# A change to a kernel

A Trainium2 kernel in raw Bass. Each change is traced through the code before it is run; then its result is given, and at the end why.

## The inputs

The reference program's inputs, by name, type and shape:

~~~text
L0_attn_a_x: float32 [4, 1024, 128]
L0_attn_a_v_w: float32 [128, 128]
L0_attn_a_v_b: float32 [128]
L0_attn_a_out_w: float32 [128, 128]
L0_attn_a_out_b: float32 [128]
L0_attn_a_qmod_w: float32 [128, 16]
L0_attn_a_qmod_b: float32 [16]
L0_attn_a_kmod_w: float32 [128, 16]
L0_attn_a_kmod_b: float32 [16]
L0_attn_a_gate_w: float32 [128, 256]
L0_attn_a_gate_b: float32 [256]
L0_attn_a_mod_w: float32 [128, 128]
L0_attn_a_mod_b: float32 [128]
L0_attn_a_mod_basis: float32 [8, 16, 16]
L0_attn_a_freqs: float32 [16, 16, 8, 2]
L0_attn_a_amps: float32 [16, 16, 8]
L0_attn_a_phases: float32 [16, 16, 8]
L0_attn_a_cq_w: float32 [128, 128]
L0_attn_a_ck_w: float32 [128, 128]
L0_attn_a_ffn_w1: float32 [128, 512]
L0_attn_a_ffn_b1: float32 [512]
L0_attn_a_ffn_w2: float32 [512, 128]
L0_attn_a_ffn_b2: float32 [128]
L0_attn_a_ln1_g: float32 [128]
L0_attn_a_ln1_b: float32 [128]
L0_attn_a_ln2_g: float32 [128]
L0_attn_a_ln2_b: float32 [128]
L0_attn_b_W_qkv: float32 [128, 3072]
L0_attn_b_W_f: float32 [64, 64]
L0_attn_b_b_f: float32 [64]
L0_attn_b_W_out: float32 [1024, 128]
L0_attn_b_b_out: float32 [128]
L0_ffn_gate_w: float32 [8, 128]
L0_ffn_lb_bias: float32 [8]
L0_ffn_w1: float32 [8, 128, 128]
L0_ffn_w2: float32 [8, 128, 128]
L0_ffn_cfc: float32 [128, 128]
L0_ffn_cproj: float32 [128, 128]
L1_attn_a_W_DQ: float32 [128, 32]
L1_attn_a_W_UQ: float32 [32, 128]
L1_attn_a_W_QR: float32 [32, 64]
L1_attn_a_W_DKV: float32 [128, 32]
L1_attn_a_W_UK: float32 [32, 128]
L1_attn_a_W_UV: float32 [32, 128]
L1_attn_a_W_KR: float32 [128, 4]
L1_attn_a_W_O: float32 [128, 128]
L1_attn_b_Wq: float32 [128, 1024]
L1_attn_b_Wkv: float32 [128, 128]
L1_attn_b_Wout: float32 [1024, 128]
L1_attn_b_bout: float32 [128]
L1_attn_b_rel_emb: float32 [32, 16]
L1_ffn_gate_w: float32 [8, 128]
L1_ffn_gate_b: float32 [8]
L1_ffn_rms_w: float32 [8]
L1_ffn_w1: float32 [8, 128, 256]
L1_ffn_b1: float32 [8, 256]
L1_ffn_w2: float32 [8, 256, 128]
L1_ffn_b2: float32 [8, 128]
~~~

## The kernel

This version passes the check below. Parts that the changes do not touch are left out, as marked.

~~~python
import math
from contextlib import ExitStack
import concourse.bass as bass
from concourse import mybir
F32 = mybir.dt.float32
BF16 = mybir.dt.bfloat16
I32 = mybir.dt.int32
ALU = mybir.AluOpType
ACT = mybir.ActivationFunctionType
AX = mybir.AxisListType
BATCH, SEQ, DIM = 4, 1024, 128
TOKENS = BATCH * SEQ
P = 128
# ... lines 14 to 20 left out
        self.eng, self.sem, self.per_turn, self.base, self.k = eng, sem, per_turn, turn * per_turn, 0
# ... lines 22 to 34 left out
    def sem(name):
        taken.append(nc.alloc_semaphore(f"{tag}_{name}"))
        return taken[-1]
# ... lines 38 to 76 left out
def load_l0_ffn(sp, D, C):
    E = 8
    for dst, src in ((C["l0_w1"][:, 0:E, :], D["L0_ffn_w1T"].rearrange("e d h -> d e h")), (C["l0_w1"][:, E, :], D["L0_ffn_cfcT"]),
# ... lines 80 to 82 left out
        sp.dma_start(dst, src).then_inc(C["ffn_in"], 16)
def load_l1_ffn(sp, D, C):
    E = 8
    for dst, src in ((C["l1_w1"][:], D["L1_ffn_w1"].rearrange("e d h -> d e h")),
# ... lines 87 to 90 left out
        sp.dma_start(dst, src).then_inc(C["ffn1_in"], 16)
def l1_ffn(nc, D, x, C, tag, out=None):
# ... lines 93 to 95 left out
    LAG, RING = 2, 4
    with ExitStack() as ctx:
        def sb(name, shape, dt=F32):
            return ctx.enter_context(nc.sbuf_tensor(f"{tag}_{name}", shape, dt))
        def pb(name, shape, dt=F32):
            return ctx.enter_context(nc.psum_tensor(f"{tag}_{name}", shape, dt))
        sem = semaphores(nc, ctx, tag)
        S = ln_scratch(sb)
# ... lines 104 to 259 left out
def l0_ffn(nc, D, x, C, tag, we_dram, ahead=None):
    E = 8
    HT = E + 1
    RING, LAG, XR = 4, 3, 3
    N = GROUPS * HT
    with ExitStack() as ctx:
        def sb(name, shape, dt=F32):
            return ctx.enter_context(nc.sbuf_tensor(f"{tag}_{name}", shape, dt))
        def pb(name, shape, dt=F32):
            return ctx.enter_context(nc.psum_tensor(f"{tag}_{name}", shape, dt))
        sem = semaphores(nc, ctx, tag)
        S = ln_scratch(sb)
# ... lines 272 to 503 left out
def l0_attn_b(nc, D, x, C, W, tag):
    HEADS, HD = 16, 64
# ... lines 506 to 508 left out
    RING = 4
    HALVES = SEQ // GROUP
    with ExitStack() as ctx:
        def sb(name, shape, dt=F32):
            return ctx.enter_context(nc.sbuf_tensor(f"{tag}_{name}", shape, dt))
        def pb(name, shape, dt=F32):
            return ctx.enter_context(nc.psum_tensor(f"{tag}_{name}", shape, dt))
        sem = semaphores(nc, ctx, tag)
        S = ln_scratch(sb)
        wq, wk = sb("wq", [P, INNER]), sb("wk", [P, INNER])
        wvo = sb("wvo", [P, HEADS, DIM])
        ones, eps = sb("ones", [P, 1]), sb("eps", [P, 1])
# ... lines 521 to 545 left out
        def _(pool):
            nc.gpsimd.memset(ksd[:], 0.0).then_inc(setup, 1)
            nc.gpsimd.memset(ones[:], 1.0).then_inc(setup, 1)
# ... lines 549 to 580 left out
        def _(dve):
# ... lines 582 to 601 left out
            def take_key_sums(b):
                dve.wait_ge(ks_done, b + 1)
                for t4 in range(2):
                    for e in range(2):
                        lo = e * HD
                        ins = nc.vector.tensor_copy(ksd[lo:lo + HD, t4 * 4:t4 * 4 + 4, 2 * t4 + e],
                                                    pY[lo:lo + HD, t4 * 4:t4 * 4 + 4])
# ... lines 609 to 661 left out
        def _(act):
# ... lines 663 to 665 left out
            def key_relu(b, tb, i):
                act.wait_ge(k_raw, b * 2 * TB + 2 * tb + i + 1)
                ks = kr[:, tb % RING, i * GROUP:(i + 1) * GROUP]
                nc.scalar.activation(ks, ks, ACT.Relu).then_inc(k_ready, 1)
# ... lines 670 to 703 left out
        def _(pe):
# ... lines 705 to 739 left out
            def key_sums(b):
# ... lines 741 to 743 left out
                for t in range(PAIRS):
                    ins = nc.tensor.matmul(pY[:, t:t + 1], ksum[:, t * P:(t + 1) * P], ones[:], start=True, stop=True)
# ... lines 746 to 830 left out
def load_l0_attn_b(sp, D, C, W):
    for dst, src in ((W["wf"][:], D["L0_attn_b_W_f"]),
# ... lines 833 to 839 left out
        sp.dma_start(dst, src).then_inc(C["l0b_in"], 16)
RUNS = ((0, 3), (3, 2), (5, 1))
def send_parts(sp, dram, b, rows, part, par, cols, repeat, sent):
    for p, (pos, n) in enumerate(RUNS):
        src = part[rows, par, p:p + 1, :].broadcast_to([rows.stop - rows.start, n, GROUP]) if repeat else part[rows, par, 0:n, :]
        sp.dma_start(dram[bass.ds(b, 1), pos:pos + n, :, cols].rearrange("o s p t -> p (o s) t"), src).then_inc(sent, 16)
def attention_rows(nc, C, tag, hd, q_stacks, k_stacks, products, table, v_at, out_dram=None, columns=None):
    HEADS = 64
    U = SEQ // P
    BLOCK = [(U // 2 + u) % U for u in range(U)]
    with ExitStack() as ctx:
        def sb(name, shape, dt=F32):
            return ctx.enter_context(nc.sbuf_tensor(f"{tag}_{name}", shape, dt))
        def pb(name, shape, dt=F32):
            return ctx.enter_context(nc.psum_tensor(f"{tag}_{name}", shape, dt))
        sem = semaphores(nc, ctx, tag)
        qs = [sb(f"qs{i}", [s["rows"], 2, SEQ], BF16) for i, s in enumerate(q_stacks)]
        ks = [s["resident"] if "resident" in s else sb(f"ks{i}", [s["rows"], 2, SEQ], BF16) for i, s in enumerate(k_stacks)]
# ... lines 858 to 870 left out
        ones_set, o_out, col_sent = sem("ones_set"), sem("o_out"), [sem("col_sent0"), sem("col_sent1")]
        const_in, loaded, v_ready = sem("const_in"), [sem("loaded0"), sem("loaded1")], sem("v_ready")
# ... lines 873 to 877 left out
        for u in range(U):
            first_chunk.append(len(chunks))
            for lo in range(0, width[u], GROUP):
                chunks.append((u, lo, min(GROUP, width[u] - lo)))
        by_act = {(0, 0), (1, 0), (2, 0), (3, 0), (7, 0)}
        NC = len(chunks)
        owner = ["act" if (u, lo) in by_act else "dve" for u, lo, _ in chunks]
# ... lines 885 to 895 left out
        for t, s in list(zip(qs, q_stacks)) + list(zip(ks, k_stacks)):
            for lo, n, src in s.get("consts", []):
                consts += [(t[lo:lo + n, i, :], src) for i in (0, 1)]
        @block.sync
        def _(sp):
            for dst, src in consts:
                sp.dma_start(dst, src).then_inc(const_in, 16)
            def load(bh, par):
                for t, s in list(zip(qs, q_stacks)) + list(zip(ks, k_stacks)):
                    for lo, n, src in s["loads"](bh) if "loads" in s else []:
                        sp.dma_start(t[lo:lo + n, par, :], src).then_inc(loaded[par], 16)
# ... lines 907 to 910 left out
            def store_columns(bh, par):
                sp.wait_ge(o_out, bh * 2 + 4)
                for dst, lo, hi in ((columns[0][bass.ds(bh * hd, hd), :], 0, hd), (columns[1][bass.ds(bh, 1), :], hd, vw)):
                    sp.dma_start(dst, co[lo:hi, par, :]).then_inc(col_sent[par], 16)
# ... lines 915 to 934 left out
        def _(pool):
            def v_copy(bh, par):
                nc.gpsimd.tensor_copy(vh[:, par, :, 0:hd], v_at(bh)).then_inc(v_ready, 1)
            if columns:
                nc.gpsimd.memset(vh[:], 1.0).then_inc(ones_set, 1)
                pool.wait_ge(ones_set, 1)
# ... lines 941 to 948 left out
        def _(pe):
            if consts:
                pe.wait_ge(const_in, 16 * len(consts))
# ... lines 952 to 955 left out
            def scores(bh, par, u, slot, free=None):
# ... lines 957 to 961 left out
                lo = BLOCK[u] * P
                for c in range(0, width[u], GROUP):
                    w = min(GROUP, width[u] - c)
                    for i, (q, k) in enumerate(products):
                        rhs = (ks[k][:, bass.ds(bh // 16 * SEQ + c, w)] if "resident" in k_stacks[k]
                               else ks[k][:, par, c:c + w])
                        ins = nc.tensor.matmul(pS[slot][:, c:c + w], qs[q][:, par, lo:lo + P], rhs,
                                               start=(i == 0), stop=(i == len(products) - 1))
                ins.then_inc(s_done, 1)
            def turn(bh, u, n, first=False):
                pe.wait_ge(e_done, n + 1)
                for c, (cu, lo, w) in enumerate(chunks):
# ... lines 974 to 977 left out
                    for a in range(lo, lo + w, P):
                        ins = nc.tensor.transpose(pX[c % 2][:, a - lo:a - lo + P], sg[:, u % 4, a:a + P], C["ident"][:])
                    ins.then_inc(t_done, 1)
            def weigh_columns(bh, par, u):
                block = BLOCK[u]
                o = pO[block // 4][0:vw, block % 4 * P:(block % 4 + 1) * P]
                if u == 0:
                    pe.wait_ge(v_ready, bh + 1)
                if u % 4 == 0:
                    pe.wait_ge(o_out, bh * 2 + 1 + u // 4)
                for c, (cu, lo, w) in enumerate(chunks):
# ... lines 989 to 991 left out
                    for a in range(lo, lo + w, P):
# ... lines 993 to 995 left out
            def weigh(bh, par, u):
# ... lines 997 to 999 left out
                if u == 0:
                    pe.wait_ge(v_ready, bh + 1)
                    pe.wait_ge(norm_done, bh + 1)
                for c, (cu, lo, w) in enumerate(chunks):
# ... lines 1004 to 1006 left out
                    for a in range(lo, lo + w, P):
# ... lines 1008 to 1024 left out
        def copies(eng, name, bh, u, out_sem, copy):
            for c, (cu, lo, w) in enumerate(chunks):
                if cu == u and owner[c] == name:
                    eng.wait_ge(t_done, bh * NC + c + 1)
                    copy(pT[:, u % 2, lo:lo + w], pX[c % 2][:, 0:w]).then_inc(out_sem, 1)
# ... lines 1030 to 1044 left out
                                        pO[par][:, 0:U * hd].rearrange("p (u d) -> p u d", d=hd),
                                        bcast(rd[:], hd), ALU.mult).then_inc(norm_done, 1)
            if out_dram is not None:
                dve.sem_inc(sent, 16)
            dve.wait_ge(loaded[0], 16 * NL)
            add_min(0, 0, 0)
            add_min(0, 1, 1)
            copies(dve, "dve", 0, 0, x_dve, nc.vector.tensor_copy)
            with dve.Fori(0, HEADS // 2) as it:
                for s in range(2 * U):
                    n = it * (2 * U) + s
                    h2, u2 = place(s + 2)
                    if u2 == 0:
                        dve.wait_ge(loaded[h2 % 2], (it * 2 + h2 + (2 - h2 % 2)) * (8 * NL))
                    add_min(h2 % 2, u2, n + 2)
                    h1, u1 = place(s + 1)
                    copies(dve, "dve", it * 2 + h1, u1, x_dve, nc.vector.tensor_copy)
                    if s % U == U - 1 and not columns:
                        norm(it * 2 + s // U, s // U)
        @block.scalar
        def _(act):
            def exps(bh, par, u, n):
                act.wait_ge(m_done, n + 1)
                if u == 0 and not isinstance(bh, int) and not columns:
                    act.wait_ge(norm_done, bh + 1)
                w = width[u]
                sums = {} if columns else dict(accum_out=den[:, par, BLOCK[u]:BLOCK[u] + 1])
                nc.scalar.activation(sg[:, u % 4, 0:w], sg[:, u % 4, 0:w], ACT.Exp, bias=mn[:, u % 4:u % 4 + 1],
                                     scale=-1.0, **sums).then_inc(e_done, 1)
            def copy(dst, src):
                return nc.scalar.activation(dst, src, ACT.Copy)
            def out_columns(bh, par, bank, turn):
                act.wait_ge(pv_done, bh * U + (4 if bank else 8))
                if bank:
                    act.wait_ge(col_sent[par], (turn + 1) * 32)
                nc.scalar.activation(co[:, par, bank * GROUP:(bank + 1) * GROUP], pO[bank][0:vw, :], ACT.Copy).then_inc(o_out, 1)
            exps(0, 0, 0, 0)
            exps(0, 0, 1, 1)
            copies(act, "act", 0, 0, x_act, copy)
            with act.Fori(0, HEADS // 2) as it:
                for s in range(2 * U):
                    if columns and s in (5, 9, 13):
                        out_columns(it * 2 + (s - 2) // U, (s - 2) // U, s % U // 4, it)
                    h2, u2 = place(s + 2)
                    if columns:
                        exps(it * 2 + h2, h2 % 2, u2, it * (2 * U) + s + 2)
                    h1, u1 = place(s + 1)
                    copies(act, "act", it * 2 + h1, u1, x_act, copy)
                    if not columns:
                        exps(it * 2 + h2, h2 % 2, u2, it * (2 * U) + s + 2)
                if columns:
                    out_columns(it * 2 + 1, 1, 0, it)
# ... lines 1097 to 1103 stand in the diff
             ((1, 1, 384, 0), (3, 1, 128, 384)))
    DIAGONAL = {4: ((384, 128),), 5: ((256, 256),), 6: ((384, 128),), 7: ((128, 128), (384, 128)), 8: ((256, 256),)}
    TABLE_AT = (0, 128, 256, 384, 512, 640, 512, 768, 640)
    LAST_OF = (7, 8)
    NB = len(BANKS)
    STEPS = NB * QUAD
    N = QUADS * STEPS
    PAIR = [[(e, 0, 0)] if t == 0 else [(e, t, 0), (e, U - t, U - t)] for e in (0, 1) for t in range(4)] + [[(0, 4, 0), (1, 4, 4)]]
    TILES = [[(2 * pair + e, u, at) for e, u, at in tile] for pair in (0, 1) for tile in PAIR]
    NT = len(TILES)
    AHEAD = 20
    FILLS = [(0, t) for t in range(NT)]
    for quad in range(1, QUADS):
        FILLS += [(quad, 0), (quad, 1), (quad - 1, NT)] + [(quad, t) for t in range(2, NT)]
    FILLS.append((QUADS - 1, NT))
    TURN = {fill: w % 2 for w, fill in enumerate(FILLS)}
    ADDED = 3
    with ExitStack() as ctx:
        def sb(name, shape, dt=F32):
            return ctx.enter_context(nc.sbuf_tensor(f"{tag}_{name}", shape, dt))
        def pb(name, shape, dt=F32):
            return ctx.enter_context(nc.psum_tensor(f"{tag}_{name}", shape, dt))
        sem = semaphores(nc, ctx, tag)
        qs, ks = sb("qs", [ALL, SLOTS, QUAD, SEQ], BF16), sb("ks", [ALL, SLOTS, QUAD, SEQ], BF16)
        et = sb("et", [P, 2, QUAD, SEQ + P])
        vh = sb("vh", [P, 2, QUAD, U, 32])
        e = sb("e", [P, E_SLOTS, GROUP])
        co = sb("co", [P, 2, 2, GROUP])
        mask = sb("mask", [P, 2 * P], BF16)
        low1 = sb("low1", [P, NT, U])
        low2 = sb("low2", [P, QUAD, U])
        rest = sb("rest", [QUAD * U, P])
        mp = sb("mp", [QUAD * U, 2, 3, P], BF16)
# ... lines 1137 to 1143 stand in the diff
        hi_ready, rest_ready, mid_ready, rows_ready, rows_out = (sem(n) for n in
            ("hi_ready", "rest_ready", "mid_ready", "rows_ready", "rows_out"))
        s2_done, e_done, multiplied, added, f_done, pv_done, o_out = (sem(n) for n in
            ("s2_done", "e_done", "multiplied", "added", "f_done", "pv_done", "o_out"))
        NL = 2 * QUAD + 2
        block = ctx.enter_context(nc.Block())
# ... lines 1150 to 1156 stand in the diff
                if quad >= SLOTS:
                    sp.wait_ge(s2_done, (quad - SLOTS + 1) * STEPS)
                h0 = quad % QUAD * QUAD
                for dst, dots, singles, lo in ((qs, qd, qm, 48), (ks, kd, km, 51)):
                    for j in range(QUAD):
                        h = h0 + j
                        sp.dma_start(dst[0:48, slot, j, :], dots[b:b + 1, :, h * HD:(h + 1) * HD, :].rearrange("o s c t -> (o s) c t")
                                     ).then_inc(stack_in[slot], 16)
                    sp.dma_start(dst[lo:lo + 3, slot], singles[b, :, h0:h0 + QUAD, :]).then_inc(stack_in[slot], 16)
            def load_table(quad):
                par = quad % 2
                if quad >= 2:
                    sp.wait_ge(multiplied, (quad - 1) * NB * ADDED)
                    sp.wait_ge(added, (quad - 1) * NB)
                for at, first, w in ((0, 0, SEQ), (SEQ, SEQ - P, P)):
                    for kind, j, n in ((0, 0, ADDED), (1, ADDED, 1)):
                        sp.dma_start(et[:, par, j:j + n, at:at + w],
                                     bass.AP(table.tensor, (kind * HEADS + quad * QUAD + j) * (SEQ + P) + first,
                                             [[1, P], [SEQ + P, n], [1, w]])).then_inc(et_in[par], 16)
            def send_rows(quad):
                sp.wait_ge(rows_ready, quad + 1)
                sp.dma_start(rows[quad % 2].rearrange("p (q t) -> q p t", t=P), mp[:, quad % 2]).then_inc(rows_out, 16)
# ... lines 1179 to 1185 stand in the diff
                for j in range(QUAD):
                    bh = quad * QUAD + j
                    for dst, lo, n in ((cx[bh * HD:(bh + 1) * HD, :], 0, HD), (den[bh:bh + 1, :], HD, 1)):
                        sp.dma_start(dst, co[j * 32 + lo:j * 32 + lo + n, par].rearrange("p a t -> p (a t)")).then_inc(sent[par], 16)
            load_stack(0)
            load_table(0)
            load_stack(1)
            send_rows(0)
            load_stack(2)
            load_table(1)
            for quad in range(QUADS):
                if quad:
                    if quad + 2 < QUADS:
                        load_stack(quad + 2)
                    if quad + 1 < QUADS:
                        load_table(quad + 1)
                    store(quad - 1)
                if quad + 1 < QUADS:
                    send_rows(quad + 1)
            store(QUADS - 1)
            for par in (0, 1):
                sp.wait_ge(sent[par], QUADS // 2 * 2 * QUAD * 16)
        def table_of(eng, n, src):
            quad, s = n // STEPS, n % STEPS
            if s < QUAD:
                eng.wait_ge(et_in[quad % 2], 64 * (quad // 2 + 1))
            t, at = et[:, quad % 2, s % QUAD, :], TABLE_AT[s // QUAD]
            if s // QUAD == 7:
                return src.rearrange("p (a t) -> p a t", a=2), t[:, at:at + 256].unsqueeze(1).broadcast_to([P, 2, 256])
            return src, t[:, at:at + GROUP]
        @block.gpsimd
        def _(pool):
            nc.gpsimd.memset(vh[:], 1.0).then_inc(ones_set, 1)
            for n in range(N):
                g, j = n // QUAD, n % QUAD
                if j != ADDED:
                    pool.wait_ge(e_done, g * ADDED + j + 1)
                    es, t = table_of(pool, n, e[:, n % E_SLOTS, :])
                    nc.gpsimd.tensor_tensor(es, es, t, ALU.mult).then_inc(multiplied, 1)
        @block.tensor
        def _(pe):
            def first_pass(quad, t):
                slot = quad % SLOTS
                if t == 0:
                    pe.wait_ge(stack_in[slot], 16 * NL * (quad // SLOTS + 1))
                tile_free(quad, t)
                bank = pP[TURN[quad, t]]
                started = set()
                for j, u, at in TILES[t]:
                    c, end = at * P, (at + U - u) * P
                    k = 0
                    while c < end:
                        to = min(end, (c // GROUP + 1) * GROUP)
                        nc.tensor.matmul(bank[:, c:to], qs[0:ROWS, slot, j, u * P:(u + 1) * P], ks[0:ROWS, slot, j, k:k + to - c],
                                         start=(c // GROUP not in started), stop=True, skip_group_check=True)
                        started.add(c // GROUP)
                        k += to - c
                        c = to
                for j, u, at in TILES[t]:
                    c = (at + U - u - 1) * P
                    ins = nc.tensor.matmul(bank[:, c:c + P], C["ident16"][:], mask[:, 0:P], start=False, stop=True, skip_group_check=True)
                ins.then_inc(p1_done, 1)
            def tile_free(quad, t):
                w = FILLS.index((quad, t))
                if w >= 2:
                    before, t_before = FILLS[w - 2]
                    if t_before == NT:
                        pe.wait_ge(rest_ready, before + 1)
                    else:
                        pe.wait_ge(p1_low, before * NT + t_before + 1)
            def turn_lows(quad):
                tile_free(quad, NT)
                pe.wait_ge(low_ready, quad + 1)
                nc.tensor.transpose(pP[TURN[quad, NT]][0:QUAD * U, 0:P], low2[:].rearrange("p j u -> p (j u)"), C["ident"][:]).then_inc(lowT_done, 1)
            def second_pass(n):
                quad, s = n // STEPS, n % STEPS
                slot, j = quad % SLOTS, s % QUAD
                if s == 0:
                    pe.wait_ge(rows_in[slot], 16 * (quad // SLOTS + 1))
                if n >= 2:
                    g, before = (n - 2) // QUAD, (n - 2) % QUAD
                    if before == ADDED:
                        pe.wait_ge(added, g + 1)
                    else:
                        pe.wait_ge(e_done, g * ADDED + before + 1)
                for i, (kb, half, w, at) in enumerate(BANKS[s // QUAD]):
                    ins = nc.tensor.matmul(pS[n % 2][:, at:at + w], ks[:, slot, j, kb * P:(kb + 1) * P],
                                           qs[:, slot, j, half * GROUP:half * GROUP + w], start=(i == 0), stop=True, skip_group_check=True)
# ... lines 1274 to 1276 left out
            def weigh(g):
# ... lines 1278 to 1280 left out
                if b == 0:
                    pe.wait_ge(v_ready, quad + 1)
# ... lines 1283 to 1292 left out
            pe.wait_ge(const_in, 64)
# ... lines 1294 to 1313 left out
        def _(act):
            def copy_v(quad):
                if quad >= 2:
                    act.wait_ge(pv_done, (quad - 1) * NB)
                nc.scalar.activation(vh[:, quad % 2, :, :, 0:HD].rearrange("p j u d -> p u j d"),
                                     v_all[:, :, quad * (QUAD * HD):(quad + 1) * (QUAD * HD)].rearrange("p u (j d) -> p u j d", d=HD),
                                     ACT.Copy).then_inc(v_ready, 1)
# ... lines 1321 to 1338 left out
            act.wait_ge(ones_set, 1)
# ... lines 1340 to 1347 left out
                    if n >= E_SLOTS:
                        act.wait_ge(pv_done, (n - E_SLOTS) // QUAD + 1)
                    nc.scalar.activation(e[:, n % E_SLOTS, :], pS[n % 2][:], ACT.Exp, scale=-1.0).then_inc(e_done, 1)
                if n % QUAD == 1 and n >= QUAD:
                    exp_added(n // QUAD - 1)
                if s == STEPS - AHEAD + 4 and quad + 1 < QUADS:
                    parts(quad + 1)
                if s == STEPS - AHEAD + 6 and quad + 1 < QUADS:
                    middle_parts(quad + 1)
                if quad and s == 1:
                    out(quad - 1, 0)
                if quad and s == 5:
                    out(quad - 1, 1)
                    if quad + 1 < QUADS:
                        copy_v(quad + 1)
            exp_added(QUADS * NB - 1)
            out(QUADS - 1, 0)
            out(QUADS - 1, 1)
        @block.vector
        def _(dve):
            def add_table(n):
                dve.wait_ge(s2_done, n + 1)
                if n >= E_SLOTS:
                    dve.wait_ge(pv_done, (n - E_SLOTS) // QUAD + 1)
                ss, t = table_of(dve, n, pS[n % 2][:])
                es = table_of(dve, n, e[:, n % E_SLOTS, :])[0]
                nc.vector.tensor_tensor(es, ss, t, ALU.add).then_inc(added, 1)
            def first_lows(quad, t):
                dve.wait_ge(p1_done, quad * NT + t + 1)
                if quad and t == 0:
                    dve.wait_ge(low_ready, quad)
                nc.vector.tensor_reduce(low1[:, t, :], pP[TURN[quad, t]][:].rearrange("p (u t) -> p u t", t=P),
                                        AX.X, ALU.min).then_inc(p1_low, 1)
            def second_lows(quad):
                dve.wait_ge(p1_low, (quad + 1) * NT)
                if quad:
                    dve.wait_ge(lowT_done, quad)
                pairs = low1[:].rearrange("p (q t) u -> p q t u", q=2)
                for u in range(U):
                    n = U - u
                    if u == 4:
                        src = pairs[:, :, 8, :].rearrange("p q (e u) -> p q e u", e=2)
                    else:
                        t, lo = (u, 0) if u < 4 else (U - u, u)
                        src = pairs[:, :, t:t + 5:4, lo:lo + n]
                    ins = nc.vector.tensor_reduce(low2[:, :, u].rearrange("p (q e) -> p q e", e=2), src, AX.X, ALU.min)
                ins.then_inc(low_ready, 1)
            def remainder(quad):
                dve.wait_ge(hi_ready, quad + 1)
                bank = pP[TURN[quad, NT]]
                nc.vector.scalar_tensor_tensor(rest[:], bank[0:QUAD * U, 0:P], -1.0, mp[:, quad % 2, 0, :], ALU.mult,
                                               ALU.subtract).then_inc(rest_ready, 1)
# ... lines 1400 to 1405 stand in the diff
            for t in range(AHEAD // 2):
                first_lows(1, t)
                if t == 1:
                    remainder(0)
                    remainder_low(0)
            for n in range(N):
                after, more = n % STEPS - (STEPS - AHEAD), n // STEPS + 1 < QUADS
                if after == 0 and more:
                    second_lows(n // STEPS + 1)
                if n % 2 == 0:
                    quad, t = (n + AHEAD) // STEPS + 1, (n + AHEAD) % STEPS // 2
                    if quad < QUADS:
                        first_lows(quad, t)
                if after == 5 and more:
                    remainder(n // STEPS + 1)
                if after == 8 and more:
                    remainder_low(n // STEPS + 1)
                if n % QUAD == ADDED:
                    add_table(n)
def l0_attn_a(nc, D, x, C, tag, out=None):
    with ExitStack() as ctx:
        h0 = ctx.enter_context(nc.sbuf_tensor(f"{tag}_h0", [P, BLOCKS, DIM], F32))
        cx = nc.dram_tensor(f"{tag}_ctx", (BATCH * DIM, SEQ), F32, kind="Internal").ap()
        den = nc.dram_tensor(f"{tag}_den", (BATCH * 16, SEQ), F32, kind="Internal").ap()
        with ExitStack() as inner:
            v_all = inner.enter_context(nc.sbuf_tensor(f"{tag}_v", [P, SEQ // P, BATCH * DIM], F32))
            pooled = inner.enter_context(nc.sbuf_tensor(f"{tag}_pooled", [P, BATCH], F32))
            NPOS = 6
            qd, kd = (nc.dram_tensor(f"{tag}_{n}", (BATCH + 1, NPOS, P, SEQ), BF16, kind="Internal").ap() for n in ("qd", "kd"))
            qm, km = (nc.dram_tensor(f"{tag}_{n}", (BATCH + 1, 3, 16, SEQ), BF16, kind="Internal").ap() for n in ("qm", "km"))
            table = nc.dram_tensor(f"{tag}_table", (2, 64, SEQ + P), F32, kind="Internal").ap()
            mods = [nc.dram_tensor(f"{tag}_mods{n}", (BATCH, n), F32, kind="Internal").ap() for n in (256, 128)]
            l0a_project(nc, D, x, C, f"{tag}p", h0, v_all, pooled, qd, kd, qm, km)
            l0a_table(nc, D, C, f"{tag}t", pooled, mods, table)
            rows = nc.dram_tensor(f"{tag}_rows", (2, 3, 4 * SEQ), BF16, kind="Internal").ap()
            attention_two_pass(nc, C, D, f"{tag}a", qd, kd, qm, km, table, rows, v_all, cx, den)
        l0a_output(nc, D, x, C, f"{tag}o", h0, cx, den, out)
def l0a_project(nc, D, x, C, tag, h0, v_all, pooled, qd, kd, qm, km):
    SCALE = -0.15 / 8 ** 0.5
    with ExitStack() as ctx:
        def sb(name, shape, dt=F32):
            return ctx.enter_context(nc.sbuf_tensor(f"{tag}_{name}", shape, dt))
        def pb(name, shape, dt=F32):
            return ctx.enter_context(nc.psum_tensor(f"{tag}_{name}", shape, dt))
        sem = semaphores(nc, ctx, tag)
        S = ln_scratch(sb)
        cq, ck, vw = sb("cq", [P, P]), sb("ck", [P, P]), sb("vw", [P, DIM])
        qmw, kmw = sb("qmw", [P, 32]), sb("kmw", [P, 32])
        mb, msign = sb("mb", [32, 1]), sb("msign", [32, 1])
        vb = sb("vb", [P, DIM])
        xn = sb("xn", [P, 2, GROUP_BLOCKS, DIM])
        xt, xr = sb("xt", [P, 2, GROUP]), sb("xr", [P, 2, GROUP])
        total = sb("total", [P, 2])
        f = {n: sb(f"f{n}", [rows, GROUP]) for n, rows in (("q", P), ("k", P), ("m", 32))}
        part = {n: sb(f"part{n}", [rows, 2, 3, GROUP], BF16) for n, rows in (("q", P), ("k", P), ("m", 32))}
        pT, pR, pQ, pK, pM, pV = (pb(n, [P, GROUP]) for n in ("pT", "pR", "pQ", "pK", "pM", "pV"))
        src = {"q": pQ, "k": pK, "m": f["m"]}
        w_in, zeroed = sem("weights_in"), sem("zeroed")
# ... lines 1464 to 1466 left out
        hi, rest, mid, low = ({n: sem(f"{n}_{w}") for n in "qkm"} for w in ("hi", "rest", "mid", "low"))
        pooled_ready = sem("pooled_ready")
        m_ready, v_ready, total_ready, sent = sem("m_ready"), sem("v_ready"), sem("total_ready"), [sem("sent0"), sem("sent1")]
# ... lines 1470 to 1473 left out
        def _(sp):
            for dst, name in ((cq, "cq_w"), (ck, "ck_w"), (vw, "v_w"), (qmw, "qmw32"), (kmw, "kmw32"), (mb, "mb32")):
                sp.dma_start(dst[:], D[f"L0_attn_a_{name}"]).then_inc(w_in, 16)
            sp.dma_start(msign[:], D["msign"]).then_inc(w_in, 16)
            sp.dma_start(vb[:], D["L0_attn_a_v_b"].broadcast_to([P, DIM])).then_inc(w_in, 16)
            for d in (qd, kd):
                sp.dma_start(d[BATCH, :, 0:8, :], D["zeros"][0:48, :].rearrange("(s c) t -> s c t", c=8)).then_inc(zeroed, 16)
            for d in (qm, km):
                sp.dma_start(d[BATCH, :, 0, :], D["zeros"][0:3, :]).then_inc(zeroed, 16)
            load_l0_ffn(sp, D, C)
            for b in range(BATCH):
                for par in (0, 1):
# ... lines 1486 to 1492 left out
                    for d, lo, tt in ((qm, 0, rt), (km, 16, t)):
                        sp.dma_start(d[bass.ds(b, 1), :, :, tt].rearrange("o s p t -> p (o s) t"),
                                     part["m"][lo:lo + 16, par, :, :]).then_inc(sent[par], 16)
            for par in (0, 1):
                sp.wait_ge(sent[par], 16 * SENDS * (BATCH + 1))
            sp.wait_ge(zeroed, 64)
# ... lines 1499 to 1512 left out
        def _(dve):
            def split(n, g, par):
                dve.wait_ge(hi[n], g + 1)
# ... lines 1516 to 1534 left out
            with dve.Fori(0, BATCH) as b:
                for par in (0, 1):
# ... lines 1537 to 1544 left out
                    nc.vector.tensor_tensor(v_all[:, par * GROUP_BLOCKS:(par + 1) * GROUP_BLOCKS, bass.ds(b * DIM, DIM)],
                                            pV[:].rearrange("p (k d) -> p k d", d=DIM),
                                            vb[:].unsqueeze(1).broadcast_to([P, GROUP_BLOCKS, DIM]), ALU.add).then_inc(v_ready, 1)
# ... lines 1548 to 1553 left out
        def _(act):
# ... lines 1555 to 1560 left out
            with act.Fori(0, BATCH) as b:
                for par in (0, 1):
                    g = b * 2 + par
                    act.wait_ge(sent[par], (b + 1) * (16 * SENDS))
                    for n, scale in (("q", SCALE), ("k", 1.0)):
                        act.wait_ge(done[n], g + 1)
                        nc.scalar.activation(part[n][:, par, 0, :], src[n][:], ACT.Copy, scale=scale).then_inc(hi[n], 1)
                    act.wait_ge(m_ready, g + 2)
                    nc.scalar.activation(part["m"][:, par, 0, :], f["m"][:], ACT.Copy).then_inc(hi["m"], 1)
# ... lines 1570 to 1576 left out
        def _(pe):
# ... lines 1578 to 1587 left out
            for s in (low["m"], m_ready, v_ready, rest["q"], rest["k"], rest["m"]):
                pe.sem_inc(s, 1)
            transposes(0, 0)
            with pe.Fori(0, BATCH) as b:
                for par in (0, 1):
# ... lines 1593 to 1601 left out
                    pe.wait_ge(v_ready, g + 1)
# ... lines 1603 to 1606 left out
def l0a_table(nc, D, C, tag, pooled, mods, table):
# ... lines 1608 to 1611 left out
    with ExitStack() as ctx:
        def sb(name, shape, dt=F32):
            return ctx.enter_context(nc.sbuf_tensor(f"{tag}_{name}", shape, dt))
        def pb(name, shape, dt=F32):
            return ctx.enter_context(nc.psum_tensor(f"{tag}_{name}", shape, dt))
        sem = semaphores(nc, ctx, tag)
# ... lines 1618 to 1629 left out
        top, one, two = sb("top", [BH, 8]), sb("one", [BH, 1]), sb("two", [BH, 1])
# ... lines 1631 to 1648 left out
        def _(sp):
            for dst, name in ((fp, "L0_attn_a_fp"), (pos, "positions"), (win, "window"), (amps, "L0_attn_a_ampsT"),
                              (gmw, "L0_attn_a_gmw"), (gmb, "L0_attn_a_gmb"), (basis, "L0_attn_a_basis"), (spread, "spread")):
                sp.dma_start(dst[:], D[name]).then_inc(w_in, 16)
# ... lines 1653 to 1760 left out
def divided_columns(sp, cx, den, dall, cg, dn, D_in, cg_in, c_in, rd_done, backwards=False):
# ... lines 1762 to 1773 left out
def l0a_output(nc, D, x, C, tag, h0, cx, den, out=None):
    FT = 4
    with ExitStack() as ctx:
        def sb(name, shape, dt=F32):
            return ctx.enter_context(nc.sbuf_tensor(f"{tag}_{name}", shape, dt))
        def pb(name, shape, dt=F32):
            return ctx.enter_context(nc.psum_tensor(f"{tag}_{name}", shape, dt))
        sem = semaphores(nc, ctx, tag)
# ... lines 1782 to 1812 left out
        def _(sp):
            for dst, name in ((ow, "out_w"), (w1, "ffn_w1"), (b1, "ffn_b1"), (b2, "ffn_b2")):
                sp.dma_start(dst[:], D[f"L0_attn_a_{name}"]).then_inc(w_in, 16)
            sp.dma_start(w2[:], D["L0_attn_a_ffn_w2"].rearrange("(t p) n -> p t n", p=P)).then_inc(w_in, 16)
            sp.dma_start(sel[:], D["spread"]).then_inc(w_in, 16)
            for dst, name in ((ob, "out_b"), (g1, "ln1_g"), (c1, "ln1_b"), (g2, "ln2_g"), (c2, "ln2_b")):
                sp.dma_start(dst[:], D[f"L0_attn_a_{name}"].broadcast_to([P, DIM])).then_inc(w_in, 16)
# ... lines 1820 to 1927 left out
def l1_attn_b(nc, D, x, C, tag, out=None):
    HD = 64
    with ExitStack() as ctx:
        ks = [ctx.enter_context(nc.sbuf_tensor(f"{tag}_k{i}", [P, (BATCH + 1) * SEQ], BF16)) for i in range(3)]
# ... lines 1932 to 1934 left out
        with ExitStack() as inner:
            v_all = inner.enter_context(nc.sbuf_tensor(f"{tag}_v", [P, SEQ // P, BATCH * HD], F32))
            l1b_project(nc, D, x, C, f"{tag}p", v_all, ks, qd, table)
            def q_part(p):
                return lambda bh: (qd[bass.ds(bh // 16, 1), p, bass.ds(bh % 16 * HD, HD), :].rearrange("o c t -> (o c) t"))
            hi, mid, low = q_part(0), q_part(1), q_part(2)
            attention_rows(
                nc, C, f"{tag}a", HD,
                q_stacks=[dict(rows=P, loads=lambda bh: [(0, HD, hi(bh)), (HD, HD, mid(bh))]),
                          dict(rows=P, loads=lambda bh: [(0, HD, hi(bh)), (HD, HD, low(bh))])],
                k_stacks=[dict(rows=P, resident=k) for k in ks],
# ... lines 1946 to 1950 left out
def l1b_project(nc, D, x, C, tag, v_all, ks, qd, table):
    HD, QT = 64, 8
    NB = 4
    SCALE = -0.125
    with ExitStack() as ctx:
        def sb(name, shape, dt=F32):
            return ctx.enter_context(nc.sbuf_tensor(f"{tag}_{name}", shape, dt))
        def pb(name, shape, dt=F32):
            return ctx.enter_context(nc.psum_tensor(f"{tag}_{name}", shape, dt))
        sem = semaphores(nc, ctx, tag)
        S = ln_scratch(sb)
# ... lines 1962 to 1969 left out
        w_in, zeroed, t_ready = sem("weights_in"), sem("zeroed"), sem("t_ready")
# ... lines 1971 to 1973 left out
        k_done, k_hi, k_rest, k_mid, k_low, v_done, v_ready = (sem(n) for n in
            ("k_done", "k_hi", "k_rest", "k_mid", "k_low", "v_done", "v_ready"))
# ... lines 1976 to 1980 left out
        def _(sp):
            for dst, name in ((wk, "Wkk"), (wv, "Wv"), (rel, "rel_by_distance"), (wq, "Wq")):
                sp.dma_start(dst[:], D[f"L1_attn_b_{name}"]).then_inc(w_in, 16)
            for p in range(3):
                sp.dma_start(qd[BATCH, p, 0:HD, :], D["zeros"]).then_inc(zeroed, 16)
            sp.wait_ge(t_ready, 2)
            sp.dma_start(table, tb[:]).then_inc(zeroed, 16)
# ... lines 1988 to 1995 left out
            sp.wait_ge(zeroed, 64)
        @block.gpsimd
        def _(pool):
# ... lines 1999 to 2002 left out
            for k in ks:
                nc.gpsimd.memset(k[:, BATCH * SEQ:], 0.0)
            powers(0)
            with pool.Fori(0, GROUPS) as g:
                pool.wait_ge(k_hi, g + 1)
                at = g * GROUP
                nc.gpsimd.tensor_copy(ks[2][HD:P, bass.ds(at, GROUP)], ks[0][HD:P, bass.ds(at, GROUP)]).then_inc(k_copied, 1)
# ... lines 2010 to 2012 left out
        def _(dve):
# ... lines 2014 to 2030 left out
            with dve.Fori(0, BATCH) as b:
                for par in (0, 1):
# ... lines 2033 to 2037 left out
                    nc.vector.tensor_tensor(fk[:], pK[:], ks[0][:, bass.ds(at, GROUP)], ALU.subtract).then_inc(k_rest, 1)
                    dve.wait_ge(v_done, g + 1)
                    nc.vector.tensor_copy(v_all[:, par * GROUP_BLOCKS:(par + 1) * GROUP_BLOCKS, bass.ds(b * HD, HD)],
                                          pV[:, 0:GROUP_BLOCKS * HD].rearrange("p (k d) -> p k d", d=HD)).then_inc(v_ready, 1)
                    dve.wait_ge(k_mid, g + 1)
                    nc.vector.tensor_tensor(ks[2][0:HD, bass.ds(at, GROUP)], fk[0:HD, :], ks[1][0:HD, bass.ds(at, GROUP)],
# ... lines 2044 to 2059 left out
        def _(act):
# ... lines 2061 to 2066 left out
            with act.Fori(0, BATCH) as b:
                for par in (0, 1):
# ... lines 2069 to 2071 left out
                    nc.scalar.activation(ks[0][:, bass.ds(at, GROUP)], pK[:], ACT.Copy).then_inc(k_hi, 1)
                    act.wait_ge(k_rest, g + 1)
                    nc.scalar.activation(ks[1][:, bass.ds(at, GROUP)], fk[:], ACT.Copy).then_inc(k_mid, 1)
# ... lines 2075 to 2113 left out
def l1b_output(nc, D, x, C, tag, cx, out=None):
    T = 8
    with ExitStack() as ctx:
        def sb(name, shape, dt=F32):
            return ctx.enter_context(nc.sbuf_tensor(f"{tag}_{name}", shape, dt))
        def pb(name, shape, dt=F32):
            return ctx.enter_context(nc.psum_tensor(f"{tag}_{name}", shape, dt))
        sem = semaphores(nc, ctx, tag)
# ... lines 2122 to 2189 left out
def l1_attn_a(nc, D, x, C, tag, out=None):
    with ExitStack() as ctx:
        cx = nc.dram_tensor(f"{tag}_ctx", (BATCH * DIM, SEQ), F32, kind="Internal").ap()
        den = nc.dram_tensor(f"{tag}_den", (BATCH * 16, SEQ), F32, kind="Internal").ap()
        with ExitStack() as inner:
            v_all = inner.enter_context(nc.sbuf_tensor(f"{tag}_v", [P, SEQ // P, BATCH * DIM], F32))
            NPOS = 6
            dram = {n: nc.dram_tensor(f"{tag}_{n}", (BATCH + 1, NPOS, rows, SEQ), BF16, kind="Internal").ap()
                    for n, rows in (("qc", P), ("kc", P), ("qr", 64), ("kr", 4))}
# ... lines 2199 to 2201 left out
def l1a_project(nc, D, x, C, tag, v_all, dram):
    L = 100
    R = 68
    with ExitStack() as ctx:
        def sb(name, shape, dt=F32):
            return ctx.enter_context(nc.sbuf_tensor(f"{tag}_{name}", shape, dt))
        def pb(name, shape, dt=F32):
            return ctx.enter_context(nc.psum_tensor(f"{tag}_{name}", shape, dt))
        sem = semaphores(nc, ctx, tag)
        S = ln_scratch(sb)
# ... lines 2212 to 2219 left out
        f = {n: sb(f"f{n}", [rows, GROUP]) for n, rows in (("q", P), ("k", P), ("r", R))}
        part = {n: sb(f"part{n}", [rows, 2, 3, GROUP], BF16) for n, rows in (("q", P), ("k", P), ("r", R))}
        pT, pL, pQ, pK, pR, pS, pV = (pb(n, [P, GROUP]) for n in ("pT", "pL", "pQ", "pK", "pR", "pS", "pV"))
        src = {"q": pQ, "k": pK, "r": f["r"]}
        w_in, zeroed = sem("weights_in"), sem("zeroed")
# ... lines 2225 to 2228 left out
        hi, rest, mid, low = ({n: sem(f"{n}_{w}") for n in "qkr"} for w in ("hi", "rest", "mid", "low"))
        r_ready, v_ready, sent = sem("r_ready"), sem("v_ready"), [sem("sent0"), sem("sent1")]
# ... lines 2231 to 2234 left out
        def _(sp):
            for dst, name in ((wl, "L1_attn_a_latents"), (wuq, "L1_attn_a_W_UQ"), (wuk, "L1_attn_a_W_UK"),
                              (wuv, "L1_attn_a_W_UV"), (wr, "L1_attn_a_rotary"), (cos, "rope_cos"), (sin, "rope_sin")):
                sp.dma_start(dst[:], D[name]).then_inc(w_in, 16)
            for n, rows in (("qc", 8), ("kc", 8), ("qr", 4), ("kr", 4)):
                sp.dma_start(dram[n][BATCH, :, 0:rows, :], D["zeros"][0:6 * rows, :].rearrange("(s c) t -> s c t", c=rows)).then_inc(zeroed, 16)
# ... lines 2241 to 2253 left out
            sp.wait_ge(zeroed, 64)
# ... lines 2255 to 2263 left out
        def _(dve):
# ... lines 2265 to 2274 left out
            with dve.Fori(0, BATCH) as b:
                for par in (0, 1):
# ... lines 2277 to 2284 left out
                    for n in "qk":
                        dve.wait_ge(hi[n], g + 1)
                        nc.vector.tensor_tensor(f[n][:], src[n][:], part[n][:, par, 0, :], ALU.subtract).then_inc(rest[n], 1)
                    dve.wait_ge(done["v"], g + 1)
                    nc.vector.tensor_copy(v_all[:, par * GROUP_BLOCKS:(par + 1) * GROUP_BLOCKS, bass.ds(b * DIM, DIM)],
                                          pV[:].rearrange("p (k d) -> p k d", d=DIM)).then_inc(v_ready, 1)
                    dve.wait_ge(hi["r"], g + 1)
# ... lines 2292 to 2296 left out
        def _(act):
# ... lines 2298 to 2302 left out
            with act.Fori(0, BATCH) as b:
                for par in (0, 1):
# ... lines 2305 to 2308 left out
                    for n in "qk":
                        act.wait_ge(done[n], g + 1)
                        nc.scalar.activation(part[n][:, par, 0, :], src[n][:], ACT.Copy).then_inc(hi[n], 1)
                    act.wait_ge(r_ready, g + 1)
                    nc.scalar.activation(part["r"][:, par, 0, :], f["r"][:], ACT.Copy).then_inc(hi["r"], 1)
# ... lines 2314 to 2318 left out
        def _(pe):
# ... lines 2320 to 2326 left out
            for s in (rope, v_ready, rest["q"], rest["k"], rest["r"]):
                pe.sem_inc(s, 1)
            transposes(0, 0)
            with pe.Fori(0, BATCH) as b:
                for par in (0, 1):
# ... lines 2332 to 2343 left out
                    pe.wait_ge(v_ready, g + 1)
# ... lines 2345 to 2348 left out
def attention_columns(nc, D, C, tag, dram, v_all, cx, den):
    HEADS, HD, ROWS, QUAD = 64, 8, 72, 4
    QUADS, U = HEADS // QUAD, SEQ // P
# ... lines 2352 to 2354 left out
    SLOTS, AHEAD = 12, 6
# ... lines 2356 to 2361 left out
    with ExitStack() as ctx:
        def sb(name, shape, dt=F32):
            return ctx.enter_context(nc.sbuf_tensor(f"{tag}_{name}", shape, dt))
        def pb(name, shape, dt=F32):
            return ctx.enter_context(nc.psum_tensor(f"{tag}_{name}", shape, dt))
        sem = semaphores(nc, ctx, tag)
        qs, ks = sb("qs", [ROWS, 2, QUAD, SEQ], BF16), sb("ks", [ROWS, 2, QUAD, SEQ], BF16)
        ceiling = sb("ceiling", [P, 2, WIDE])
        vh = sb("vh", [P, 2, QUAD, U, 32])
        e = sb("e", [P, SLOTS, WIDE])
# ... lines 2372 to 2374 left out
        const_in, loaded, v_ready, ones_set = sem("const_in"), [sem("loaded0"), sem("loaded1")], sem("v_ready"), sem("ones_set")
# ... lines 2376 to 2382 left out
        def _(sp):
            sp.dma_start(ceiling[:], D["causal_ceiling"]).then_inc(const_in, 16)
            def load(quad, par):
                for j in range(QUAD):
                    h = quad % 4 * QUAD + j
                    for dst, lo, name, rows, c in ((qs, 0, "qc", 8, h * 8), (ks, 0, "kc", 8, h * 8),
                                                   (qs, 48, "qr", 4, h * 4), (ks, 48, "kr", 4, 0)):
                        src = dram[name][bass.ds(quad // 4, 1), :, bass.ds(c, rows), :]
                        sp.dma_start(dst[lo:lo + 6 * rows, par, j, :],
                                     src.rearrange("o s c t -> (o s) c t")).then_inc(loaded[par], 16)
            def store(quad, par):
                sp.wait_ge(o_out, quad * 2 + 4)
                for j in range(QUAD):
                    bh = quad * QUAD + j
                    for dst, lo, n in ((cx[bass.ds(bh * HD, HD), :], 0, HD), (den[bass.ds(bh, 1), :], HD, 1)):
                        sp.dma_start(dst, co[j * 32 + lo:j * 32 + lo + n, par].rearrange("p a t -> p (a t)")).then_inc(sent[par], 16)
# ... lines 2399 to 2410 left out
        def _(pool):
            def v_copy(quad, par):
                nc.gpsimd.tensor_copy(vh[:, par, :, :, 0:HD].rearrange("p j u d -> p u j d"),
                                      v_all[:, :, bass.ds(quad * (QUAD * HD), QUAD * HD)]
                                      .rearrange("p u (j d) -> p u j d", d=HD)).then_inc(v_ready, 1)
            nc.gpsimd.memset(vh[:], 1.0).then_inc(ones_set, 1)
            pool.wait_ge(ones_set, 1)
# ... lines 2418 to 2425 left out
        def _(pe):
# ... lines 2427 to 2430 left out
            def scores(it, m):
# ... lines 2432 to 2437 left out
                for kb, half, first, w, at in UNITS[unit]:
                    lo = half * GROUP + first
                    ins = nc.tensor.matmul(pS[m % 2][:, at:at + w], ks[:, par, j, kb * P:(kb + 1) * P],
                                           qs[:, par, j, lo:lo + w], start=True, stop=True, skip_group_check=True)
                ins.then_inc(s_done, 1)
            def weigh(it, s):
                q, unit, piece = place(s)
                if piece == 0:
                    pe.wait_ge(e_done, it * TURN + s + QUAD)
                    if unit == 0:
                        pe.wait_ge(v_ready, it * 2 + q + 1)
# ... lines 2449 to 2451 left out
                for n in PIECES[unit][piece]:
                    kb, half, first, w, at = UNITS[unit][n]
                    for j in range(QUAD):
                        ins = nc.tensor.matmul(pO[half][32 * j:32 * j + 32, first:first + w], vh[:, q, j, kb, :],
                                               e[:, (s - piece + j) % SLOTS, at:at + w], start=(kb == 0),
# ... lines 2457 to 2470 left out
        def _(act):
            def exps(it, s):
                act.wait_ge(clipped, it * TURN + s + 1)
                es = e[:, s % SLOTS, :]
# ... lines 2475 to 2499 left out
        def _(dve):
            dve.wait_ge(const_in, 16)
            with dve.Fori(0, QUADS // 2) as it:
                for s in range(TURN):
                    unit = place(s)[1]
                    es = e[:, s % SLOTS, :]
# ... lines 2506 to 2513 left out
def l1a_output(nc, D, x, C, tag, cx, den, out=None):
    with ExitStack() as ctx:
        def sb(name, shape, dt=F32):
            return ctx.enter_context(nc.sbuf_tensor(f"{tag}_{name}", shape, dt))
        def pb(name, shape, dt=F32):
            return ctx.enter_context(nc.psum_tensor(f"{tag}_{name}", shape, dt))
        sem = semaphores(nc, ctx, tag)
# ... lines 2521 to 2564 left out
def build(nc, D, out):
    with ExitStack() as ctx:
# ... lines 2567 to 2569 left out
        loaded = ctx.enter_context(nc.semaphore("x_loaded"))
# ... lines 2571 to 2579 left out
        C.update(ident=ident, mhalf=mhalf, ident16=ident16, flip=flip)
# ... lines 2581 to 2613 left out
def kernel(**inputs):
# ... lines 2615 to 2622 left out
    positions = (np.stack([distance / SEQ, root, np.ones(SEQ)]) / (2 * np.pi)).astype(np.float32)
# ... lines 2624 to 2633 left out
    for unit, at in ((0, 512), (0, 1024), (0, 1408), (1, 0), (1, 256), (1, 512), (1, 1024), (1, 1408)):
# ... lines 2635 to 2644 left out
    arrays = {
# ... lines 2646 to 2648 left out
        "zeros": np.zeros((64, SEQ), bf16), "ones": np.ones((3, SEQ), bf16), "minus_ones": -np.ones((3, SEQ), bf16),
        "positions": positions, "window": np.broadcast_to(window, (64, SEQ)),
        "msign": np.repeat(np.float32([-1, 1]), 16).reshape(32, 1),
        "spread": np.kron(np.eye(16), np.ones((1, 8))).astype(np.float32),
# ... lines 2653 to 2714 left out
~~~

## The check

Each version is built for the chip and then run in the instruction-level simulator with its race detector on. The run must end, and the outputs must be finite and agree with the reference within bounds. A version can fail by a data race, a semaphore race, a deadlock, NaN or inf, wrong values, a read of memory that it has not written, or a refusal by the build. The simulator fills memory that was never written with NaN and refuses most reads of bytes that still belong to an earlier tile. The race detector takes semaphore waits and drains, with what follows from them, as order. Queue order serves between TensorE's matmuls and transposes, except in the row-tile case below; on another engine it does not order a compute instruction's write after an earlier compute instruction's read, whatever the distance. It also counts as data races, when nothing orders them, two engines on one PSUM bank and 32-partition quadrant, reads included; two matmuls from different row tiles of one tiling mode into one bank and quadrant; and two Pool instructions in which different Q7 cores both read or both write the same 16 partitions, the cores being counted from each operand's start partition. A wait on an engine's compute instruction covers its earlier compute instructions. Most reads of SBUF or PSUM bytes last written under another tensor's name are refused, padding included.

## Change 1, to the kernel above

~~~diff
--- before.py
+++ after.py
@@ -1097,7 +1097,7 @@
 def attention_two_pass(nc, C, D, tag, qd, kd, qm, km, table, rows, v_all, cx, den):
     HEADS, HD, QUAD, U = 64, 8, 4, SEQ // P
     QUADS = HEADS // QUAD
-    ROWS, ALL = 54, 57
+    ROWS, LOW, ALL = 96, 96, P
     SLOTS, E_SLOTS = 3, 12
     BANKS = (((0, 0, 512, 0),), ((1, 0, 512, 0),), ((2, 0, 512, 0),), ((3, 0, 512, 0),), ((4, 0, 512, 0),),
              ((5, 0, 384, 0), (7, 0, 128, 384)), ((0, 1, 512, 0),), ((6, 0, 256, 0), (2, 1, 256, 256)),
@@ -1137,7 +1137,7 @@
         pP = [pb(f"pP{i}", [P, SEQ]) for i in range(2)]
         pS = [pb(f"pS{i}", [P, GROUP]) for i in range(2)]
         pO = [pb(f"pO{i}", [P, GROUP]) for i in range(2)]
-        const_in, ones_set, v_ready = sem("const_in"), sem("ones_set"), sem("v_ready")
+        const_in, ones_set, v_ready, zeroed = sem("const_in"), sem("ones_set"), sem("v_ready"), sem("zeroed")
         stack_in, rows_in = [sem(f"stack_in{i}") for i in range(SLOTS)], [sem(f"rows_in{i}") for i in range(SLOTS)]
         et_in, sent = [sem("et_in0"), sem("et_in1")], [sem("sent0"), sem("sent1")]
         p1_done, p1_low, low_step, low_ready, lowT_done = (sem(n) for n in ("p1_done", "p1_low", "low_step", "low_ready", "lowT_done"))
@@ -1150,7 +1150,8 @@
         @block.sync
         def _(sp):
             sp.dma_start(mask[:], D["later_key"]).then_inc(const_in, 16)
-            for dst, src in ((qs[51:54], "minus_ones"), (ks[48:51], "ones"), (ks[54:57], "ones")):
+            sp.wait_ge(zeroed, 4)
+            for dst, src in ((qs[51:54], "minus_ones"), (ks[48:51], "ones"), (ks[LOW:LOW + 3], "ones")):
                 sp.dma_start(dst.rearrange("p s j t -> p (s j) t"), D[src].unsqueeze(1).broadcast_to([3, SLOTS * QUAD, SEQ])).then_inc(const_in, 16)
             def load_stack(quad):
                 slot, b = quad % SLOTS, quad // QUAD
@@ -1179,7 +1180,7 @@
                 sp.wait_ge(rows_out, 16 * (quad + 1))
                 if quad >= SLOTS:
                     sp.wait_ge(s2_done, (quad - SLOTS + 1) * STEPS)
-                sp.dma_start(qs[ROWS:ALL, quad % SLOTS].rearrange("p j t -> p (j t)"), rows[quad % 2]).then_inc(rows_in[quad % SLOTS], 16)
+                sp.dma_start(qs[LOW:LOW + 3, quad % SLOTS].rearrange("p j t -> p (j t)"), rows[quad % 2]).then_inc(rows_in[quad % SLOTS], 16)
             def store(quad):
                 par = quad % 2
                 sp.wait_ge(o_out, quad * 2 + 2)
@@ -1400,6 +1401,9 @@
             def remainder_low(quad):
                 dve.wait_ge(mid_ready, quad + 1)
                 nc.vector.tensor_tensor(mp[:, quad % 2, 2, :], rest[:], mp[:, quad % 2, 1, :], ALU.subtract).then_inc(rows_ready, 1)
+            for lo, hi in ((32, 64), (64, P)):
+                nc.vector.memset(qs[lo:hi], 0.0).then_inc(zeroed, 1)
+                nc.vector.memset(ks[lo:hi], 0.0).then_inc(zeroed, 1)
             for t in range(NT):
                 first_lows(0, t)
             second_lows(0)
~~~

### Trace

1. The hunks, in order.
 - Constants: `ROWS` 54 to 96, new `LOW` = 96, `ALL` 57 to 128. These touch the shapes of `qs` and `ks`, and the contraction length of both passes.
 - A new semaphore `zeroed`.
 - SP: `wait_ge(zeroed, 4)` after the mask load; the second block of ones in `ks` moves from 54:57 to 96:99.
 - SP: the low rows of `qs` move from 54:57 to 96:99.
 - DVE: four memsets, on `qs` and `ks` at partitions 32:64 and 64:128.

2. Shapes and space. `qs` is [128, 3, 4, 1024] BF16, which is 3·4·1024·2 = 24,576 bytes per partition, as before. A 57-partition tensor already reserves its bytes on all 128 partitions, so nothing grows. `LOW:LOW + 3` is 96:99, inside 128. The source `rows[quad % 2]` is (3, 4096) and the destination rearranges to [3, 4096]. The shapes match.

3. Are the memsets legal? Starts are 32 with 32 partitions and 64 with 64 partitions; neither passes partition 128 or starts off a quadrant. The operand is SBUF, contiguous bf16, on VectorE. There is no tensor input, so the two-input hazard does not arise. Legal.

4. Does the new wait end? The memsets stand before `for t in range(NT): first_lows(0, t)`, whose first wait is `p1_done >= 1`. Nothing printed between the definitions and the memsets waits. `zeroed` goes 1, 2, 3, 4 and SP passes. PE then needs `const_in` 64: the mask plus three constant DMAs is 4·16 = 64, so the count still agrees. No cycle: DVE memsets, SP loads, PE, DVE lows.

5. Is DMA over memset ordered? Partitions 32:47 of both stacks, 48:50 and 51:53 are zeroed and later written by DMA. Every such DMA (`const_in`, `load_stack(0)`, and the rest) is issued by SP after `zeroed >= 4`, which needs all four completed increments. The low-row DMA is later in the same queue. The mask DMA issued before the wait writes `mask`, another tensor. Ordered.

6. Who writes each byte of the first pass, `qs[0:96]` by `ks[0:96]`?
 - 0:48: the dot DMAs, four per stack, covering all j.
 - `qs` 48:51 singles, 51:54 minus ones; `ks` 48:51 ones, 51:54 singles.
 - 54:96: the memsets at 32:64 and 64:128, for both stacks and every slot.
 Partitions 0:31 are not zeroed, but 0:48 is loaded before each use. `stack_in` is awaited at 16·10 for quad 0, and NL = 2·4+2 = 10 equals 2·(4+1) DMAs. Does PE order after the memsets? `const_in >= 64` includes DMAs issued after the SP wait, so the order follows. No stale or NaN byte.

7. Second pass, all 128 partitions. `qs` 96:99 comes from the row DMA, awaited through `rows_in`; `ks` 96:99 is ones, covered by `const_in`. Partitions 99:128 are zero on both sides, and no printed DMA writes them. The products at 54:95 and 99:127 are 0·0. The sum is dots, singles, and low·1, as when the low rows stood at 54:57.

8. Does the first pass now read rows that SP is writing? With `ROWS` = 96, the first pass ends at partition 95 and the low rows begin at 96. For quad 0, `first_pass` may run while `rows_in` is pending: disjoint. Had `ROWS` covered 96, the previous quad's low rows would enter the minima; it does not.

9. Slot reuse, middle and last. Quad 3 reuses slot 0: `load_stack(3)` waits `s2_done >= STEPS`, and the row write waits the same `(3-3+1)*STEPS`. Quad 15 also uses slot 0 and waits 13·STEPS, the end of quad 12. The static rows 54:95 and 99:127 are never overwritten, so one clearing serves all 16 quads.

10. TensorE tiling. Does a changed K mix row tiles in a bank? Both operands start at partition 0. The 96-row products share `pP` with the mask product, which uses all 128 rows from partition 0; K = 96 needs more than a 64-row tile. The second pass in `pS` has K = 128 throughout. No row tile starts elsewhere. Output partitions, columns and `start` flags are unchanged, so the `has_written` behaviour of the Trainium skill's PSUM page stays as it was.

11. Neighbours. After the memsets, DVE reads `pP` and writes `low1`; neither overlaps the stacks. Pool's `memset(vh[:])` is another tensor; sharing a port with DVE costs only time. `zeroed` has one waiter and one incrementing engine, with threshold equal to the total. The name carries this stage's tag, distinct from the projection's.

12. Left out: 1294 to 1313 hold PE's driving order. The printed waits inside `first_pass` and `second_pass`, with `const_in`, carry the case. No fault was found. The riskiest new access is the read of padding 54:95 and 99:127, closed by the four memsets and `sp.wait_ge(zeroed, 4)` ahead of the constants that PE awaits. The forecast is a pass.

Verdict before the run: it passes the check (chance of passing: 93 in 100).

### Result

The version passed the check. It also gave the right result on a Trainium2 chip.

## Why change 1 passed

A near version failed with a data race:

~~~text
RaceCondition: Serialization hazard (Pool instruction with Q7 core 0 writing SBUF partitions 32-47 then Pool instruction with Q7 core 2 writing SBUF partitions 32-47): the earlier instruction is Pool instruction #26 and engine Pool is only synchronized with Pool instructions through #25 when the current instruction issues; two Q7 cores both reading, or both writing, the same 16 SBUF partitions at the same time can corrupt data and hang the Pool engine (seen on trn2 hardware). Make the Pool engine wait for the earlier instruction's completion before it issues the current one.
Earlier instruction:
[cut]
~~~

From that version to this one:

~~~diff
--- before.py
+++ after.py
@@ -1217,6 +1217,4 @@
         @block.gpsimd
         def _(pool):
-            for lo, hi in ((32, 64), (64, P)):
-                nc.gpsimd.memset(ks[lo:hi], 0.0).then_inc(zeroed, 1)
             nc.gpsimd.memset(vh[:], 1.0).then_inc(ones_set, 1)
             for n in range(N):
@@ -1406,4 +1404,5 @@
             for lo, hi in ((32, 64), (64, P)):
                 nc.vector.memset(qs[lo:hi], 0.0).then_inc(zeroed, 1)
+                nc.vector.memset(ks[lo:hi], 0.0).then_inc(zeroed, 1)
             for t in range(NT):
                 first_lows(0, t)
~~~

The easiest place to break was the clearing of the new padding. The passes now read rows 0:96 and 0:128, and rows 54:96 and 99:128 of both stacks have no writer but the memsets. All four stand on DVE, each increments `zeroed`, and `sp.wait_ge(zeroed, 4)` precedes the constant and stack DMAs, so `pe.wait_ge(const_in, 64)` also orders PE after the clearing.

The near version put the two `ks` memsets on Pool, directly before `nc.gpsimd.memset(vh[:], 1.0)`, with no Pool wait between. The message reports two Q7 cores writing the same 16 partitions with no completion wait between; the check counts the cores from each operand's start partition. The memset of `ks[32:64]` starts at 32, so core 0 writes 32-47. The `vh` memset starts at 0, so core 2 writes 32-47. The message names no tensors, but this is likely the pair, since `ks[64:P]` does not touch 32-47. The two tensors differ; sharing the 16 partitions is enough.

`nc.vector.memset(ks[lo:hi], 0.0)` removes this. Pool is left with the `vh` memset and multiplies on `e` and the table, all starting at partition 0, so each core keeps its own partitions. The version passed in the simulator and was right on the chip.

The trace in hindsight. The forecast was right. Steps 5 to 7 decided it: each padding row is zeroed before SP's constants, and PE waits for those.

Step 8 is false in one detail: "the previous quad's low rows would enter the minima". With `SLOTS` = 3 a slot holds the low rows of three quads earlier. Its conclusion stands, since the first pass stops at row 95.

Recounted: NL = 10, `const_in` = 64, 24,576 bytes and 13·STEPS for quad 15 hold. Step 11 looked at Pool's neighbours for overlap and port time but not for core mapping. Nothing fails there, because Pool gains no instruction. Step 12 names left-out PE driving lines; the pass settles that doubt for the simulator, and the chip result was right too.

To carry over. When padding rows are cleared by a memset starting at a partition other than 0, check the engine: on Pool, a following instruction that starts at another partition and writes some of the same 16-partition groups can give them to another Q7 core, even in a different tensor, and then needs a completion wait or an explicit Pool drain between them.
